# Cross-attention score stage split into four steps, with the end of the self-attention slot loop and the norm work of the cross-attention loop rescheduled around it

A Trainium2 kernel in Tile, reviewed for correctness before it was run.

## The reference

~~~python
import numpy as np
import jax
import jax.numpy as jnp
def _softmax(x, axis=-1):
    return jax.nn.softmax(x, axis=axis)
def _gelu(x):
    return jax.nn.gelu(x, approximate=True)
def _silu(x):
    return jax.nn.silu(x)
def _sigmoid(x):
    return jax.nn.sigmoid(x)
def _layernorm(x, axis=-1, eps=1e-05):
    m = jnp.mean(x, axis=axis, keepdims=True)
    v = jnp.var(x, axis=axis, keepdims=True)
    return (x - m) / jnp.sqrt(v + eps)
def _scatter_add(tgt, idx, src, axis=0):
    return tgt.at[idx].add(src)
def _segment_sum(src, seg, n):
    return jax.ops.segment_sum(src, seg, n)
kernel_name = 'mk_pixart_resid_d1_seqx_r4_b2ca75'
def setup_inputs(seed: int=0):
    np.random.seed(seed)
    _w = jnp.asarray
    def _rec_inputs():
        import jax
        import jax.numpy as jnp
        _rk = jax.random.key(seed)
        x = -0.0002928 + 1 * jax.random.normal(jax.random.fold_in(_rk, 1), (2, 1024, 256), jnp.float32)
        _lenS = 1024 - jax.random.randint(jax.random.fold_in(_rk, 7), (2,), 0, max(1, 1024 // 4) + 1, jnp.int32)
        _lenS2 = 77 - jax.random.randint(jax.random.fold_in(_rk, 8), (2,), 0, max(1, 77 // 4) + 1, jnp.int32)
        cond_1024 = 0.000887014 + 1.03683 * jax.random.normal(jax.random.fold_in(_rk, 11), (2, 256), jnp.float32)
        _ctx_1024P = jax.random.normal(jax.random.fold_in(_rk, 12), (2, 16, 256), jnp.float32)
        _ctx_1024c = jax.random.dirichlet(jax.random.fold_in(_rk, 512), 0.3 * jnp.ones((16,), jnp.float32), (2, 77))
        _ctx_1024t = jnp.einsum('bsk,bkd->bsd', _ctx_1024c, _ctx_1024P)
        _ctx_1024t = _ctx_1024t * jax.lax.rsqrt(jnp.mean(jnp.square(_ctx_1024t)) + 1e-12) * 0.953939
        ctx_1024 = -0.000761806 + 0.999296 * (_ctx_1024t + 0.3 * jax.random.normal(jax.random.fold_in(_rk, 612), (2, 77, 256), jnp.float32))
        return (x, cond_1024, ctx_1024)
    x, cond_1024, ctx_1024 = _rec_inputs()
    def _L0_xcond_setup():
        import jax, jax.numpy as jnp
        import numpy as np
        import math
        B, S, CTX, D, H, DH = (2, 512, 64, 256, 16, 64)
        INNER = H * DH
        DFF = 4 * D
        def layernorm(x, eps=1e-05):
            m = jnp.mean(x, axis=-1, keepdims=True)
            v = jnp.var(x, axis=-1, keepdims=True)
            return (x - m) * jax.lax.rsqrt(v + eps)
        def adaln(x, t, w, b):
            emb = t @ w + b
            scale, shift = jnp.split(emb, 2, axis=-1)
            return layernorm(x) * (1.0 + scale) + shift
        def mha(xq, ctx, wq, wk, wv, wo, bo):
            b, sq, _ = xq.shape
            sk = ctx.shape[1]
            q = (xq @ wq).reshape(b, sq, H, DH).transpose(0, 2, 1, 3)
            k = (ctx @ wk).reshape(b, sk, H, DH).transpose(0, 2, 1, 3)
            v = (ctx @ wv).reshape(b, sk, H, DH).transpose(0, 2, 1, 3)
            scores = jnp.einsum('bhqd,bhkd->bhqk', q, k) / math.sqrt(DH)
            attn = jax.nn.softmax(scores, axis=-1)
            out = jnp.einsum('bhqk,bhkd->bhqd', attn, v)
            out = out.transpose(0, 2, 1, 3).reshape(b, sq, INNER)
            return out @ wo + bo
        def glu_ff(x, w1, b1, w2, b2):
            u = x @ w1 + b1
            a, gate = jnp.split(u, 2, axis=-1)
            return a * jax.nn.gelu(gate, approximate=False) @ w2 + b2
        key = jax.random.key(seed)
        ks = jax.random.split(key, 24)
        s = 1.0 / math.sqrt(D)
        def n(k, shape, scale=1.0):
            return jax.random.normal(k, shape, dtype=jnp.float32) * scale
        return {'x': n(ks[0], (B, S, D)), 't': n(ks[1], (B, 1, D)), 'context': n(ks[2], (B, CTX, D)), 'attn1_wq': n(ks[3], (D, INNER), s), 'attn1_wk': n(ks[4], (D, INNER), s), 'attn1_wv': n(ks[5], (D, INNER), s), 'attn1_wo': n(ks[6], (INNER, D), s), 'attn1_bo': n(ks[7], (D,), 0.01), 'attn2_wq': n(ks[8], (D, INNER), s), 'attn2_wk': n(ks[9], (D, INNER), s), 'attn2_wv': n(ks[10], (D, INNER), s), 'attn2_wo': n(ks[11], (INNER, D), s), 'attn2_bo': n(ks[12], (D,), 0.01), 'ff_w1': n(ks[13], (D, 2 * DFF), s), 'ff_b1': n(ks[14], (2 * DFF,), 0.01), 'ff_w2': n(ks[15], (DFF, D), 1.0 / math.sqrt(DFF)), 'ff_b2': n(ks[16], (D,), 0.01), 'norm1_w': n(ks[17], (D, 2 * D), s), 'norm1_b': n(ks[18], (2 * D,), 0.01), 'norm2_w': n(ks[19], (D, 2 * D), s), 'norm2_b': n(ks[20], (2 * D,), 0.01), 'norm3_w': n(ks[21], (D, 2 * D), s), 'norm3_b': n(ks[22], (2 * D,), 0.01)}
    _L0_xcond_all = _L0_xcond_setup()
    _L0_xcond_in = {k: v for k, v in _L0_xcond_all.items() if k in ('attn1_wq', 'attn1_wk', 'attn1_wv', 'attn1_wo', 'attn1_bo', 'attn2_wq', 'attn2_wk', 'attn2_wv', 'attn2_wo', 'attn2_bo', 'ff_w1', 'ff_b1', 'ff_w2', 'ff_b2', 'norm1_w', 'norm1_b', 'norm2_w', 'norm2_b', 'norm3_w', 'norm3_b')}
    del _L0_xcond_all
    def _L0_ffn_setup():
        import jax, jax.numpy as jnp
        import numpy as np
        EPS = 1e-05
        def rmsnorm(x):
            return x * jax.lax.rsqrt(jnp.mean(x * x, axis=-1, keepdims=True) + EPS)
        def act_quant(x):
            scale = 127.0 / jnp.clip(jnp.max(jnp.abs(x), axis=-1, keepdims=True), 1e-05)
            q = jnp.clip(jnp.round(x * scale), -128.0, 127.0) / scale
            return x + jax.lax.stop_gradient(q - x)
        def weight_quant(w):
            scale = 1.0 / jnp.clip(jnp.mean(jnp.abs(w)), 1e-05)
            q = jnp.clip(jnp.round(w * scale), -1.0, 1.0) / scale
            return w + jax.lax.stop_gradient(q - w)
        def bitlinear(x, w, b):
            xq = act_quant(rmsnorm(x))
            wq = weight_quant(w)
            return jnp.einsum('bsd,fd->bsf', xq, wq) + b
        key = jax.random.key(seed)
        k0, k1, k2 = jax.random.split(key, 3)
        B, S, D, F = (2, 2048, 256, 1024)
        x = jax.random.normal(k0, (B, S, D), dtype=jnp.float32)
        w1 = jax.random.normal(k1, (F, D), dtype=jnp.float32) * (1.0 / np.sqrt(D))
        b1 = jnp.zeros((F,), dtype=jnp.float32)
        w2 = jax.random.normal(k2, (D, F), dtype=jnp.float32) * (1.0 / np.sqrt(F))
        b2 = jnp.zeros((D,), dtype=jnp.float32)
        return {'x': x, 'w1': w1, 'b1': b1, 'w2': w2, 'b2': b2}
    _L0_ffn_all = _L0_ffn_setup()
    _L0_ffn_in = {k: v for k, v in _L0_ffn_all.items() if k in ('w1', 'b1', 'w2', 'b2')}
    del _L0_ffn_all
    return {'x': x, 'cond_1024': cond_1024, 'ctx_1024': ctx_1024, 'L0_xcond_attn1_wq': _L0_xcond_in['attn1_wq'], 'L0_xcond_attn1_wk': _L0_xcond_in['attn1_wk'], 'L0_xcond_attn1_wv': _L0_xcond_in['attn1_wv'], 'L0_xcond_attn1_wo': _L0_xcond_in['attn1_wo'], 'L0_xcond_attn1_bo': _L0_xcond_in['attn1_bo'], 'L0_xcond_attn2_wq': _L0_xcond_in['attn2_wq'], 'L0_xcond_attn2_wk': _L0_xcond_in['attn2_wk'], 'L0_xcond_attn2_wv': _L0_xcond_in['attn2_wv'], 'L0_xcond_attn2_wo': _L0_xcond_in['attn2_wo'], 'L0_xcond_attn2_bo': _L0_xcond_in['attn2_bo'], 'L0_xcond_ff_w1': _L0_xcond_in['ff_w1'], 'L0_xcond_ff_b1': _L0_xcond_in['ff_b1'], 'L0_xcond_ff_w2': _L0_xcond_in['ff_w2'], 'L0_xcond_ff_b2': _L0_xcond_in['ff_b2'], 'L0_xcond_norm1_w': _L0_xcond_in['norm1_w'], 'L0_xcond_norm1_b': _L0_xcond_in['norm1_b'], 'L0_xcond_norm2_w': _L0_xcond_in['norm2_w'], 'L0_xcond_norm2_b': _L0_xcond_in['norm2_b'], 'L0_xcond_norm3_w': _L0_xcond_in['norm3_w'], 'L0_xcond_norm3_b': _L0_xcond_in['norm3_b'], 'L0_ffn_w1': _L0_ffn_in['w1'], 'L0_ffn_b1': _L0_ffn_in['b1'], 'L0_ffn_w2': _L0_ffn_in['w2'], 'L0_ffn_b2': _L0_ffn_in['b2']}
def reference(x, cond_1024, ctx_1024, L0_xcond_attn1_wq, L0_xcond_attn1_wk, L0_xcond_attn1_wv, L0_xcond_attn1_wo, L0_xcond_attn1_bo, L0_xcond_attn2_wq, L0_xcond_attn2_wk, L0_xcond_attn2_wv, L0_xcond_attn2_wo, L0_xcond_attn2_bo, L0_xcond_ff_w1, L0_xcond_ff_b1, L0_xcond_ff_w2, L0_xcond_ff_b2, L0_xcond_norm1_w, L0_xcond_norm1_b, L0_xcond_norm2_w, L0_xcond_norm2_b, L0_xcond_norm3_w, L0_xcond_norm3_b, L0_ffn_w1, L0_ffn_b1, L0_ffn_w2, L0_ffn_b2):
    import jax
    import jax.numpy as jnp
    def _L0_xcond_ref(x, t, context, attn1_wq, attn1_wk, attn1_wv, attn1_wo, attn1_bo, attn2_wq, attn2_wk, attn2_wv, attn2_wo, attn2_bo, ff_w1, ff_b1, ff_w2, ff_b2, norm1_w, norm1_b, norm2_w, norm2_b, norm3_w, norm3_b):
        import jax, jax.numpy as jnp
        import numpy as np
        import math
        B, S, CTX, D, H, DH = (2, 512, 64, 256, 16, 64)
        INNER = H * DH
        DFF = 4 * D
        def layernorm(x, eps=1e-05):
            m = jnp.mean(x, axis=-1, keepdims=True)
            v = jnp.var(x, axis=-1, keepdims=True)
            return (x - m) * jax.lax.rsqrt(v + eps)
        def adaln(x, t, w, b):
            emb = t @ w + b
            scale, shift = jnp.split(emb, 2, axis=-1)
            return layernorm(x) * (1.0 + scale) + shift
        def mha(xq, ctx, wq, wk, wv, wo, bo):
            b, sq, _ = xq.shape
            sk = ctx.shape[1]
            q = (xq @ wq).reshape(b, sq, H, DH).transpose(0, 2, 1, 3)
            k = (ctx @ wk).reshape(b, sk, H, DH).transpose(0, 2, 1, 3)
            v = (ctx @ wv).reshape(b, sk, H, DH).transpose(0, 2, 1, 3)
            scores = jnp.einsum('bhqd,bhkd->bhqk', q, k) / math.sqrt(DH)
            attn = jax.nn.softmax(scores, axis=-1)
            out = jnp.einsum('bhqk,bhkd->bhqd', attn, v)
            out = out.transpose(0, 2, 1, 3).reshape(b, sq, INNER)
            return out @ wo + bo
        def glu_ff(x, w1, b1, w2, b2):
            u = x @ w1 + b1
            a, gate = jnp.split(u, 2, axis=-1)
            return a * jax.nn.gelu(gate, approximate=False) @ w2 + b2
        h1 = adaln(x, t, norm1_w, norm1_b)
        x = mha(h1, h1, attn1_wq, attn1_wk, attn1_wv, attn1_wo, attn1_bo) + x
        h2 = adaln(x, t, norm2_w, norm2_b)
        x = mha(h2, context, attn2_wq, attn2_wk, attn2_wv, attn2_wo, attn2_bo) + x
        h3 = adaln(x, t, norm3_w, norm3_b)
        x = glu_ff(h3, ff_w1, ff_b1, ff_w2, ff_b2) + x
        return x
    def _L0_ffn_ref(x, w1, b1, w2, b2):
        import jax, jax.numpy as jnp
        import numpy as np
        EPS = 1e-05
        def rmsnorm(x):
            return x * jax.lax.rsqrt(jnp.mean(x * x, axis=-1, keepdims=True) + EPS)
        def act_quant(x):
            scale = 127.0 / jnp.clip(jnp.max(jnp.abs(x), axis=-1, keepdims=True), 1e-05)
            q = jnp.clip(jnp.round(x * scale), -128.0, 127.0) / scale
            return x + jax.lax.stop_gradient(q - x)
        def weight_quant(w):
            scale = 1.0 / jnp.clip(jnp.mean(jnp.abs(w)), 1e-05)
            q = jnp.clip(jnp.round(w * scale), -1.0, 1.0) / scale
            return w + jax.lax.stop_gradient(q - w)
        def bitlinear(x, w, b):
            xq = act_quant(rmsnorm(x))
            wq = weight_quant(w)
            return jnp.einsum('bsd,fd->bsf', xq, wq) + b
        h = bitlinear(x, w1, b1)
        h = jax.nn.gelu(h, approximate=False)
        return bitlinear(h, w2, b2)
    x = x + _L0_xcond_ref(_layernorm(x, axis=-1), cond_1024[:, None, :], ctx_1024, L0_xcond_attn1_wq, L0_xcond_attn1_wk, L0_xcond_attn1_wv, L0_xcond_attn1_wo, L0_xcond_attn1_bo, L0_xcond_attn2_wq, L0_xcond_attn2_wk, L0_xcond_attn2_wv, L0_xcond_attn2_wo, L0_xcond_attn2_bo, L0_xcond_ff_w1, L0_xcond_ff_b1, L0_xcond_ff_w2, L0_xcond_ff_b2, L0_xcond_norm1_w, L0_xcond_norm1_b, L0_xcond_norm2_w, L0_xcond_norm2_b, L0_xcond_norm3_w, L0_xcond_norm3_b)
    x = x + _L0_ffn_ref(_layernorm(x, axis=-1), L0_ffn_w1, L0_ffn_b1, L0_ffn_w2, L0_ffn_b2)
    return x
_drawn_inputs = setup_inputs
def setup_inputs(seed=0):
    import zlib
    import numpy as np
    out = dict(_drawn_inputs(seed))
    spreads = {'L0_ffn_b1': (0.0, 0.336), 'L0_ffn_b2': (0.0, 0.344)}
    factors = {'L0_xcond_attn1_bo': 8.0,
     'L0_xcond_attn2_bo': 8.0,
     'L0_xcond_ff_b1': 8.0,
     'L0_xcond_ff_b2': 22.551,
     'L0_xcond_norm1_b': 6.012,
     'L0_xcond_norm2_b': 23.505,
     'L0_xcond_norm3_b': 8.0}
    for name, (base, spread) in spreads.items():
        noise = np.random.default_rng([zlib.crc32(name.encode()), seed]).standard_normal(out[name].shape)
        drawn = base * np.exp(spread * noise) if base else spread * noise
        out[name] = jnp.asarray(drawn.astype(out[name].dtype))
    for name, factor in factors.items():
        out[name] = (out[name] * factor).astype(out[name].dtype)
    return out
~~~

## The kernel before

This version passed the check below.

Parts that the change does not touch are left out, as marked.

~~~python
from contextlib import ExitStack
import concourse.bass as bass
import concourse.tile as tile
from concourse import mybir
from concourse.masks import make_identity
from concourse._compat import with_exitstack
FP = mybir.dt.float32
BF = mybir.dt.bfloat16
I32 = mybir.dt.int32
AF = mybir.ActivationFunctionType
ALU = mybir.AluOpType
AX = mybir.AxisListType
ET = mybir.EngineType
P = 128
B, S, D = 2, 1024, 256
CTX = 77
H, DH = 16, 64
NP = H // 2
INNER = H * DH
DFF = 4 * D
F = 1024
NT = B * S // P
TB = S // P
DC = D // P
EPS = 1e-5
QSCALE = 1.0 / DH ** 0.5
MAGIC = 12582912.0
@with_exitstack
def block_kernel(ctx: ExitStack, tc: tile.TileContext, a: dict, out: bass.AP):
    nc = tc.nc
    PSUM = bass.MemoryType.PSUM
    def g(name):
        return a["L0_" + name]
    ps2 = ctx.enter_context(tc.tile_pool(name="ps2", bufs=2, space=PSUM))
    def two_banks(name):
        return ps2.tile([P, 1024], FP, tag="s", name=name)
    const = ctx.enter_context(tc.tile_pool(name="const", bufs=1))
    small = ctx.enter_context(tc.tile_pool(name="small", bufs=2))
    hpool = ctx.enter_context(tc.tile_pool(name="hT", bufs=2))
    w8 = ctx.enter_context(tc.tile_pool(name="w8", bufs=2))
    dram = ctx.enter_context(
        tc.tile_pool(name="dram", bufs=1, space=bass.MemoryType.DRAM)
    )
    r_sb = const.tile([P, NT, D], FP, name="r_sb")
    xv = a["x"].rearrange("b (t p) d -> p (b t) d", p=P)
    ident = const.tile([P, P], FP, name="ident")
    make_identity(nc, ident)
    ident_bf = const.tile([P, P], BF, name="ident_bf")
    nc.vector.tensor_copy(ident_bf, ident)
    ones = const.tile([P, P], FP, name="ones")
    nc.gpsimd.memset(ones, 1.0)
    NV = 32
    vecT = const.tile([P, NV], FP, name="vecT")
    scsh = const.tile([P, 3, 2, DC, B], FP, name="scsh")
    def load_row(name, n, pool=const):
        t = pool.tile([P, n], FP, name="row_" + name)
        nc.sync.dma_start(out=t, in_=g(name).partition_broadcast(P))
        return t
    def newton_rsqrt(dst, x, n):
        t = small.tile([P, n], FP, tag=f"nr{n}", name="nr")
# ... lines 61 to 71 left out
    class Norm:
        def __init__(self, n, b, xnp):
            self.n, self.b, self.xnp = n, b, xnp
            self.mv = small.tile([P, TB, 2], FP, tag="mv8", name="mv")
            self.r = small.tile([P, TB], FP, tag="r8", name="r8")
            self.nm = small.tile([P, TB], FP, tag="nm8", name="nm8")
            self.xn = {}
        def stats(self, t):
            st = small.tile([P, 6], FP, tag="st6", name="st")
            nc.vector.bn_stats(st, r_sb[:, self.b * TB + t, :])
            nc.vector.bn_aggr(self.mv[:, t, :], st)
        def root(self):
            w = small.tile([P, TB], FP, tag="w8", name="w8")
# ... lines 85 to 89 left out
        def centred(self, t):
            half = t // 4
            if t % 4 == 0:
                self.xn[half] = self.xnp.tile([P, 4, D], FP, tag="xn", name="xn")
# ... lines 94 to 97 left out
        def turned(self, half, c, bank):
            if half == 0 and c == 0:
                self.hT = hpool.tile([P, DC, S], FP, tag="hT", name=f"h{self.n}T_{self.b}")
# ... lines 101 to 112 left out
            )
    def add_row(t, n, row):
        v = r_sb[:, t : t + n, :]
        nc.gpsimd.tensor_tensor(v, v, row.unsqueeze(1).to_broadcast([P, n, D]), ALU.add)
    NU = B * NP * 2
    SLOTS = TB // 2
    LAG = 6
    gu_stack = ExitStack()
    gu = gu_stack.enter_context(tc.tile_pool(name="gu", bufs=2))
    with ExitStack() as sa:
        p1 = sa.enter_context(tc.tile_pool(name="self1", bufs=1))
        p2 = sa.enter_context(tc.tile_pool(name="self2", bufs=2))
        p3 = sa.enter_context(tc.tile_pool(name="self3", bufs=14))
        xnp = sa.enter_context(tc.tile_pool(name="xn1", bufs=2))
        psx = sa.enter_context(tc.tile_pool(name="psx", bufs=1, space=PSUM))
# ... lines 128 to 133 left out
        def load_pair(n):
            at = n % NP * P
            for held, w in ((wks, "wk"), (wqs, "wq")):
                held[n] = p2.tile([P, DC, P], FP, tag=w, name=w)
# ... lines 138 to 143 left out
        def load_wv(n):
            at = n % (NP // 2) * 256
            wvs[n] = p2.tile([P, DC, 256], FP, tag="wv", name="wv")
            nc.sync.dma_start(
# ... lines 148 to 150 left out
        def load_wo(n):
            at = n % (NP // 2) * 2
            wos[n] = p2.tile([P, 2, D], FP, tag="wo", name="wo")
            nc.sync.dma_start(
# ... lines 155 to 157 left out
        vec = p1.tile([NV, P], FP, name="vec")
        nw0 = p2.tile([P, DC, 2 * D], FP, tag="pacc", name="nw0")
        nw12 = w8.tile([P, 2, DC, 2 * D], FP, tag="aT", name="nw12")
        nw = [nw0, nw12[:, 0, :, :], nw12[:, 1, :, :]]
        ctx_sb = w8.tile([CTX, B, D], FP, tag="aT", name="ctx_sb")
# ... lines 163 to 194 left out
        bo2 = load_row("xcond_attn2_bo", D)
        ffb2 = load_row("xcond_ff_b2", D)
        nc.sync.dma_start(out=ctx_sb, in_=a["ctx_1024"].rearrange("b k d -> k b d"))
        def piece_bank(name):
            return psx.tile([P, 512], FP, tag="f", name=name)
        def project(b, pair, which, half):
            held, w = (qTs, wqs) if which == "q" else (kTs, wks)
            at = (b, pair)
            w = w[b * NP + pair]
            if half == 0:
                pool = w8 if which == "q" else p2
                held[at] = pool.tile([P, S], FP, tag=which + "T", name=which + "T")
            pp = piece_bank("pp")
            for c in range(DC):
                nc.tensor.matmul(
# ... lines 210 to 216 left out
            if which == "q":
                nc.scalar.mul(o, pp, QSCALE)
            else:
                nc.scalar.copy(o, pp)
        def values(b, grp, t):
            if t == 0:
                vs[b, grp] = w8.tile([P, TB, 2 * P], FP, tag="v", name="v")
            pp = piece_bank("pv1")
            for i in range(2):
                for c in range(DC):
                    nc.tensor.matmul(
                        pp[:, i * 256 : (i + 1) * 256],
                        lhsT=h1T[b][:, c, (t + i) * P : (t + i + 1) * P],
                        rhs=wvs[b * NP // 2 + grp][:, c, :],
                        start=(c == 0),
                        stop=(c == DC - 1),
                    )
            nc.scalar.copy(
                vs[b, grp][:, t : t + 2, :], pp.rearrange("p (t d) -> p t d", d=256)
            )
        def back_to_tokens(b, grp, t):
            aT = aTs[b, grp]
            po = piece_bank("po")
            for i in range(2):
                for pp in range(2):
                    nc.tensor.matmul(
                        po[:, i * D : (i + 1) * D],
                        lhsT=aT[:, pp, (t + i) * P : (t + i + 1) * P],
                        rhs=wos[b * NP // 2 + grp][:, pp, :],
                        start=(pp == 0),
                        stop=(pp == 1),
                    )
            rv = r_sb[:, b * TB + t : b * TB + t + 2, :]
            nc.vector.tensor_tensor(rv, po.rearrange("p (t d) -> p t d", d=D), rv, ALU.add)
        def place(u):
            return u // (2 * NP), u // 2 % NP, u % 2
        def scores(u, kb):
            b, pair, qh = place(u)
            sc = two_banks("sc")
            for j in range(2):
                rows = slice(j * DH, (j + 1) * DH)
                nc.tensor.matmul(
                    sc[:, j * 512 : (j + 1) * 512],
                    lhsT=kTs[b, pair][rows, kb * P : (kb + 1) * P],
                    rhs=qTs[b, pair][rows, qh * 512 : (qh + 1) * 512],
# ... lines 262 to 264 left out
            sT[u, kb] = p3.tile([P, 1024], FP, tag="sT", name="sT")
            return sc
        def running_max(u, kb, sc):
            if kb == 1:
                maccs[u] = p2.tile([P, 1024], FP, tag="macc", name="macc")
            if kb:
                old = sT[u, 0] if kb == 1 else maccs[u]
                nc.vector.tensor_tensor(maccs[u], old, sc, ALU.max)
        def max_transposed(u):
            mt = two_banks("mt")
            for i in range(8):
                at = slice(i * P, (i + 1) * P)
                nc.tensor.transpose(mt[:, at], maccs[u][:, at], ident)
            mcols[u] = small.tile([P, 8], FP, tag="mcol", name="mcol")
            nc.vector.tensor_reduce(
                mcols[u], mt.rearrange("q (n k) -> q n k", k=P), AX.X, ALU.max
            )
            del maccs[u]
        def max_everywhere(u):
            mbs[u] = psx.tile([P, 1024], FP, tag="mb", name="mb")
# ... lines 285 to 292 left out
        def exponential(u, kb):
            t = sT[u, kb]
            nc.scalar.activation(t, t, AF.Exp)
            if u == NU - 1:
                return
            if kb == 1:
                paccs[u] = p2.tile([P, 1024], FP, tag="pacc", name="pacc")
            if kb:
                old = sT[u, 0] if kb == 1 else paccs[u]
                nc.gpsimd.tensor_tensor(paccs[u], old, t, ALU.add)
        def times_v(u, kb):
            b, pair, qh = place(u)
            if kb == 0:
                pavs[u] = psx.tile([P, 512], FP, tag="av", name="pav")
            for j in range(2):
# ... lines 308 to 314 left out
                )
            del sT[u, kb]
        def home(u):
            b, pair, qh = place(u)
            return aTs[b, pair // 2][:, pair % 2, qh * 512 : (qh + 1) * 512]
        def evacuated(u):
            b, pair, qh = place(u)
            if pair % 2 == 0 and qh == 0:
                aTs[b, pair // 2] = w8.tile([P, 2, S], FP, tag="aT", name="aT")
            nc.scalar.copy(home(u), pavs.pop(u))
        def sums_by_ones(tot, src, start, stop):
            for j in range(2):
# ... lines 327 to 333 left out
        def summed(u):
            if u in paccs:
                tots[u] = two_banks("tot")
                sums_by_ones(tots[u], paccs.pop(u), True, True)
            rinvs[u] = p1.tile([P, 512], FP, tag="rinv", name="rinv")
            nc.scalar.copy(rinvs[u], tots.pop(u)[:, :512])
        def inverted(u, part):
            at = slice(part * P, (part + 1) * P)
            nc.vector.reciprocal(rinvs[u][:, at], rinvs[u][:, at])
        def normalised(u):
            nc.gpsimd.tensor_tensor(home(u), home(u), rinvs.pop(u), ALU.mult)
        h1T, mvs, rws, xns, pts = {}, {}, {}, {}, {}
        def first_stats(b, half):
            st = small.tile([P, 4, 6], FP, tag="st4", name="st")
            mv = mvs[b, half] = p1.tile([P, 4, 2], FP, tag="mv4", name="mv", bufs=4)
            rw = rws[b, half] = p1.tile([P, 3, 4], FP, tag="rw4", name="rw", bufs=4)
# ... lines 350 to 361 left out
        def first_xn(b, half, on_act):
            xn = xns[b, half] = xnp.tile([P, 4, D], FP, tag="xn", name="xn")
# ... lines 364 to 373 left out
        def first_turned(b, half):
            if b not in h1T:
                h1T[b] = hpool.tile([P, DC, S], FP, tag="hT", name=f"h1T_{b}")
# ... lines 377 to 400 left out
        def shift_scale(n):
            pe = piece_bank("pe")
            for oc in range(4):
                for c in range(DC):
# ... lines 405 to 418 left out
        HK = H * CTX
        HALF = HK // 2
        REST = HALF - 4 * P
        KB = B * CTX
        GU = 10 * D
        gd = [dram.tile([P, DC, HK], FP, name=f"gd{b}") for b in range(B)]
        ud = [dram.tile([HK, D], FP, name=f"ud{b}") for b in range(B)]
        cT = const.tile([P, DC, B, CTX], FP, name="cT")
        cross_home = [gu.tile([P, GU], FP, tag="gu", name=f"cw{i}") for i in range(2)]
        class CrossPair:
            def __init__(self, pair):
                self.pair = pair
                home, at = cross_home[pair % 2], 0
                def part(n):
                    nonlocal at
                    at += n
                    return home[:, at - n : at]
                self.w = {k: part(DC * P) for k in ("wk", "wv", "wq")}
                self.wo = part(D)
# ... lines 438 to 450 left out
            def keys_values(self):
                pk = piece_bank("pk2")
                for i, k in enumerate(("wk", "wv")):
                    for c in range(DC):
# ... lines 455 to 462 left out
            def queries_turned(self):
                pt = piece_bank("pt_wq")
                for c in range(DC):
                    at = slice(c * P, (c + 1) * P)
                    nc.tensor.transpose(pt[:, at], self.w["wq"][:, at], ident)
                nc.scalar.mul(self.wqT, pt[:, :D], QSCALE)
            def g_head(self, j):
                rows = slice(j * DH, (j + 1) * DH)
                pg = piece_bank("pg")
                for c in range(DC):
                    nc.tensor.matmul(
# ... lines 474 to 479 left out
                nc.scalar.copy(self.g, pg[:, : DC * KB])
                at = (2 * self.pair + j) * CTX
                gv = self.g.rearrange("p (c b k) -> p c b k", c=DC, b=B)
                for b in range(B):
                    nc.sync.dma_start(out=gd[b][:, :, at : at + CTX], in_=gv[:, :, b, :])
            def u_head(self, j):
                rows = slice(j * DH, (j + 1) * DH)
                pu = piece_bank("pu2")
                for b in range(B):
                    nc.tensor.matmul(
                        pu[:CTX, b * D : (b + 1) * D],
                        lhsT=self.kv[rows, KB + b * CTX : KB + (b + 1) * CTX],
                        rhs=self.wo[rows, :],
                        start=True,
                        stop=True,
                    )
                nc.scalar.copy(self.u[:CTX, :], pu[:CTX, :])
                at = (2 * self.pair + j) * CTX
                for b in range(B):
                    nc.sync.dma_start(
                        out=ud[b][at : at + CTX, :], in_=self.u[:CTX, b * D : (b + 1) * D]
                    )
        def context_turned():
            for b in range(B):
                pt = piece_bank("pt_c")
                for c in range(DC):
                    nc.tensor.transpose(
                        pt[:, c * P : c * P + CTX],
                        ctx_sb[:, b, c * P : (c + 1) * P],
                        ident[:CTX, :CTX],
                    )
                nc.vector.tensor_copy(
                    cT[:, :, b, :], pt[:, : DC * P].rearrange("p (c k) -> p c k", k=P)[:, :, :CTX]
                )
        Gs, Us = {}, {}
        def load_g(b):
            Gs[b] = gu.tile([P, GU], FP, tag="gu", name="G")[:, : DC * HK].rearrange(
# ... lines 517 to 519 left out
        def load_u(b):
            Us[b] = gu.tile([P, GU], FP, tag="gu", name="U").rearrange("p (c d) -> p c d", d=D)
            for half in range(2):
                at = half * HALF
                nc.sync.dma_start(
                    out=Us[b][:, half * 5 : half * 5 + 4, :],
                    in_=ud[b][at : at + 512, :].rearrange("(c p) d -> p c d", p=P),
                )
                nc.sync.dma_start(
                    out=Us[b][:REST, half * 5 + 4, :], in_=ud[b][at + 512 : at + HALF, :]
                )
        norms, prs2 = {}, {}
        HB = 4
        def cross_scores(n, half):
            b, qb = n // TB, n % TB
            hT = norms[1, b].hT
            sc = two_banks("sc2")
            for i in range(2):
                at = (half * 2 + i) * HB * CTX
                for c in range(DC):
                    nc.tensor.matmul(
                        sc[:, i * 512 : i * 512 + HB * CTX],
                        lhsT=hT[:, c, qb * P : (qb + 1) * P],
                        rhs=Gs[b][:, c, at : at + HB * CTX],
                        start=(c == 0),
                        stop=(c == DC - 1),
                    )
            sv = sc.rearrange("p (i x) -> p i x", i=2)[:, :, : HB * CTX].rearrange(
                "p i (h k) -> p i h k", k=CTX
            )
            m = small.tile([P, 2, HB], FP, tag="m8", name="m8")
            nc.vector.tensor_reduce(m, sv, AX.X, ALU.max)
            prs2[n, half] = p3.tile([P, 1024], FP, tag="sT", name="pr2")
            ph = prs2[n, half][:, :HALF].rearrange("p (h k) -> p h k", k=CTX)
            nc.vector.tensor_tensor(
                ph.rearrange("p (i h) k -> p i h k", i=2),
                sv,
                m.unsqueeze(3).to_broadcast([P, 2, HB, CTX]),
                ALU.subtract,
            )
            nc.scalar.activation(ph, ph, AF.Exp)
            tot = small.tile([P, 2 * HB], FP, tag="t8", name="t8")
            nc.vector.tensor_reduce(tot, ph, AX.X, ALU.add)
            nc.vector.reciprocal(tot, tot)
            nc.gpsimd.tensor_tensor(
                ph, ph, tot.unsqueeze(2).to_broadcast([P, 2 * HB, CTX]), ALU.mult
            )
        pT2s = {}
        def cross_turned(n, part):
            pt = psx.tile([P, 1024], FP, tag="mb", name="pt_a") if part == 0 else piece_bank("pt_b")
            i, w = 0, REST if part else P
            for half in range(2):
                for c in ([4] if part else range(4)):
                    nc.tensor.transpose(
                        pt[:w, i * P : (i + 1) * P],
                        prs2[n, half][:, c * P : c * P + w],
                        ident,
                    )
                    i += 1
            t = pT2s[n, part] = p3.tile([P, 1024], FP, tag="sT", name="pT2")
            if part == 0:
                nc.scalar.copy(t[:, :512], pt[:, :512])
                nc.vector.tensor_copy(t[:, 512:], pt[:, 512:])
            else:
                nc.scalar.copy(t[:w, : 2 * P], pt[:w, : 2 * P])
                del prs2[n, 0], prs2[n, 1]
        def cross_out(n):
            b = n // TB
            po = psx.tile([P, 512], FP, tag="av", name="po2")
            for half in range(2):
                for c in range(5):
                    part, i, w = (1, half, REST) if c == 4 else (0, half * 4 + c, P)
                    nc.tensor.matmul(
                        po[:, :D],
                        lhsT=pT2s[n, part][:w, i * P : (i + 1) * P],
                        rhs=Us[b][:w, half * 5 + c, :],
                        start=(half + c == 0),
                        stop=(half == 1 and c == 4),
                    )
            rv = r_sb[:, n, :]
            nc.vector.tensor_tensor(rv, po[:, :D], rv, ALU.add)
            del pT2s[n, 0], pT2s[n, 1]
        def norm_piece(n, b, half, c):
            norms[n, b].turned(half, c, piece_bank("pt_n"))
        def norm_begin(n, b):
            norms[n, b] = Norm(n, b, xnp)
        pieces, inner, extras = {}, {}, {}
        def at_slot(held, slot, *job):
            held.setdefault(slot, []).append(job)
        NG = B * NP // 2
        NS = NU * SLOTS
        for n in range(NG):
            b, grp = n // (NP // 2), n % (NP // 2)
            at = 4 * SLOTS * n
            for k in range(4):
                which, half = "kq"[k // 2], k % 2
                pieces[at + k if n else at + 4 + k] = (project, b, 2 * grp + 1, which, half)
                pieces[at + (25 if n < NG - 1 else 23) + k] = (back_to_tokens, b, grp, 2 * k)
                if n:
                    pieces[at + ((-9, -8, -3, -2) if n > 1 else (-8, -7, -3, -2))[k]] = (
                        project, b, 2 * grp, which, half
                    )
                pieces[at + (-1, 4, 5, 6)[k] if n else at + k] = (values, b, grp, 2 * k)
            if n + 1 < NG:
                at_slot(extras, at + 1, load_pair, 2 * n + 2)
# ... lines 625 to 630 left out
        extras[2] += [(first_y, 1, 0), (first_turned, 1, 0), (first_T, 1, 0), (first_root, 1, 1),
                      (first_xn, 1, 1, True)]
        extras[3] = [(first_y, 1, 1), (first_turned, 1, 1), (first_T, 1, 1), (add_row, TB, TB, bo1)]
        extras[4] = [(shift_scale, 1)]
        extras[5] = [(shift_scale, 2)]
        extras[6] = [(context_turned,)]
        crosses = [CrossPair(pair) for pair in range(NP)]
        slots = iter(range(9, NS, 2))
        for pair, x in enumerate(crosses):
            at_slot(extras, max(7, 12 * pair - 4), x.load)
            for job in ((x.keys_values,), (x.queries_turned,), (x.g_head, 0), (x.u_head, 0),
                        (x.g_head, 1), (x.u_head, 1)):
                at_slot(inner, next(slots), *job)
        first = 78
        at_slot(extras, first - 1, norm_begin, 1, 0)
        for t in range(TB):
            at_slot(extras, first + t, lambda t=t: norms[1, 0].stats(t))
            at_slot(extras, first + 9 + t, lambda t=t: norms[1, 0].centred(t))
            if t % 2:
                at_slot(extras, first + 18 + t, add_row, t - 1, 2, bo2)
        at_slot(extras, first + 8, lambda: norms[1, 0].root())
        for k in range(4):
            at_slot(inner, first + 18 + 2 * k, norm_piece, 1, 0, k // 2, k % 2)
        at_slot(extras, 112, load_g, 0)
        at_slot(extras, 112, load_u, 0)
        for slot, n, half in ((NS, 0, 0), (NS, 0, 1), (NS + 1, 1, 0), (NS + 2, 1, 1),
                              (NS + 3, 2, 0), (NS + 4, 2, 1)):
            at_slot(inner, slot, cross_scores, n, half)
        for n in range(2):
            for job in ((cross_turned, n, 0), (cross_turned, n, 1), (cross_out, n)):
                at_slot(inner, NS + 6 + n, *job)
        pv = psx.tile([P, 512], FP, tag="f", name="pv")
        nc.tensor.transpose(pv[:, :NV], vec, ident[:NV, :NV])
        nc.vector.tensor_copy(vecT, pv[:, :NV])
        first_stats(0, 0)
        first_root(0, 0)
        first_xn(0, 0, True)
# ... lines 668 to 678 left out
        first_T(0, 1)
        add_row(0, TB, bo1)
        for slot in range(NS + 11):
            u, q = slot // SLOTS, slot % SLOTS
            new = [(u, 2 * q + i, scores(u, 2 * q + i)) for i in range(2)] if slot < NS else []
            for v, kb, sc in new:
                nc.scalar.copy(sT[v, kb], sc)
            v = slot // SLOTS - 1 if q else slot // SLOTS - 2
            old = [(v, 2 * ((q - 1) % SLOTS) + i) for i in range(2)] if 0 <= v < NU else []
            for at in old:
                shifted(*at)
                exponential(*at)
            for v, kb, sc in new:
                running_max(v, kb, sc)
            if slot < NS:
                for job in inner.pop(slot, []):
                    job[0](*job[1:])
            w, k = (slot - LAG) // SLOTS, (slot - LAG) % SLOTS
            if 0 <= w < NU:
                for i in range(2):
                    if w == NU - 1:
                        if k + i == 0:
                            tots[w] = piece_bank("tot_last")
                        sums_by_ones(tots[w], sT[w, 2 * k + i], k + i == 0, k == SLOTS - 1 and i == 1)
                    times_v(w, 2 * k + i)
                if k == SLOTS - 1:
                    evacuated(w)
            if q == 0 and 0 <= u - 1 < NU:
                max_transposed(u - 1)
            if slot == NS + 5:
                summed(NU - 1)
                for part in range(4):
                    inverted(NU - 1, part)
                normalised(NU - 1)
            elif q == 2 and 0 <= u - 2 < NU - 1:
                summed(u - 2)
                inverted(u - 2, 0)
            elif q == 3 and 0 <= u - 2 < NU - 1:
                inverted(u - 2, 1)
                if u - 2 == NU - 2:
                    for part in range(2, 4):
                        inverted(u - 2, part)
                    normalised(u - 2)
            elif q == 0 and 0 <= u - 3 < NU - 2:
                inverted(u - 3, 2)
                inverted(u - 3, 3)
                normalised(u - 3)
            for job in extras.pop(slot, []):
                job[0](*job[1:])
            if slot >= NS:
                for job in inner.pop(slot, []):
                    job[0](*job[1:])
            if slot in pieces:
                pieces[slot][0](*pieces[slot][1:])
            if q == 0 and 0 <= u - 1 < NU:
                max_everywhere(u - 1)
        assert not extras and not inner and max(pieces) < NS + 11
        after = {}
        norm_begin(1, 1)
        for t in range(TB):
            at_slot(after, 3 if t < 4 else 4, lambda t=t: norms[1, 1].stats(t))
            at_slot(after, 5 if t < 4 else 6, lambda t=t: norms[1, 1].centred(t))
        at_slot(after, 4, lambda: norms[1, 1].root())
        for k in range(4):
            at_slot(after, 6 + k // 2, norm_piece, 1, 1, k // 2, k % 2)
            at_slot(after, 7, add_row, TB + 2 * k, 2, bo2)
        at_slot(after, 8, norm_begin, 2, 0)
        for t in range(TB):
            at_slot(after, 9 + t // 4, lambda t=t: norms[2, 0].stats(t))
            at_slot(after, 11 + t // 4, lambda t=t: norms[2, 0].centred(t))
            if t % 2:
                at_slot(after, 13, add_row, t - 1, 2, ffb2)
        at_slot(after, 10, lambda: norms[2, 0].root())
        for k in range(4):
            at_slot(after, 12 + k // 2, norm_piece, 2, 0, k // 2, k % 2)
        ffw1 = []
        for c in range(DC):
            t = w8.tile([P, 2 * DFF], FP, tag="v", name=f"ffw1_{c}")
            nc.sync.dma_start(out=t, in_=g("xcond_ff_w1")[c * P : (c + 1) * P, :])
            ffw1.append(t)
        ffw2 = w8.tile([P, DFF // P, D], FP, tag="aT", name="ffw2")
        nc.sync.dma_start(out=ffw2, in_=g("xcond_ff_w2").rearrange("(c p) n -> p c n", p=P))
        w1T = w8.tile([P, DC, F], BF, tag="qT", name="w1T")
        w2T = w8.tile([P, F // P, D], BF, tag="qT", name="w2T")
        raws = {}
        for name in ("w1", "w2"):
            raws[name] = [
                p2.tile([P, 1024], FP, tag="kT" if name == "w1" else "pacc", name="raw")
                for _ in range(2)
            ]
            for i in range(2):
                if name == "w1":
                    src = g("ffn_w1").rearrange("(c p) d -> p c d", p=P)[:, 4 * i : 4 * i + 4, :]
                    dst = raws[name][i].rearrange("p (c d) -> p c d", d=D)
                else:
                    src = g("ffn_w2")[i * P : (i + 1) * P, :]
                    dst = raws[name][i]
                nc.sync.dma_start(out=dst, in_=src)
        sws, wqs8 = {}, {}
        def ternary_scale(name):
            part = small.tile([P, 2], FP, tag="wpart", name="wpart")
# ... lines 780 to 783 left out
            nc.vector.tensor_tensor(part[:, 0:1], part[:, 0:1], part[:, 1:2], ALU.add)
            pm = piece_bank("pm")
            nc.tensor.matmul(pm[:, 0:1], lhsT=ones, rhs=part[:, 0:1], start=True, stop=True)
            sw = sws[name] = const.tile([P, 1], FP, name="sw_" + name)
            nc.vector.tensor_scalar(sw, pm[:, 0:1], 1.0 / (F * D), 1e-5, ALU.mult, ALU.max)
            inv = small.tile([P, 1], FP, tag="winv", name="winv")
            nc.vector.reciprocal(inv, sw)
            wqs8[name] = p2.tile([P, 2048], BF, tag="macc", name="wq")
# ... lines 792 to 801 left out
        def ternary_turned(name, k):
            wq = wqs8[name]
            pt = psx.tile([P, 8, P], BF, tag="f", name="pt_w")
            for i in range(8):
                if name == "w1":
                    at = i * D + k * P
                else:
                    at = i % 2 * F + (4 * k + i // 2) * P
                nc.tensor.transpose(pt[:, i, :], wq[:, at : at + P], ident_bf)
            if name == "w1":
                nc.scalar.copy(w1T[:, k, :], pt.rearrange("p f q -> p (f q)"))
            else:
                nc.scalar.copy(
                    w2T[:, 4 * k : 4 * k + 4, :].rearrange("p a d -> p (a d)"),
                    pt.rearrange("p f q -> p (f q)"),
                )
        for i, name in enumerate(("w1", "w2")):
            at_slot(after, 10 + i, ternary_scale, name)
            at_slot(after, 13 + i, ternary_round, name)
            at_slot(after, 14 + i, ternary_turned, name, 0)
            at_slot(after, 14 + i, ternary_turned, name, 1)
        for n in range(3, NT + 1):
            if n < NT:
                cross_scores(n, 0)
            cross_turned(n - 1, 0)
            if n < NT:
                cross_scores(n, 1)
                if n == TB - 1:
                    load_g(1)
            cross_turned(n - 1, 1)
            cross_out(n - 1)
            if n - 1 == TB - 1:
                load_u(1)
            for job in after.pop(n, []):
                job[0](*job[1:])
        for job in after.pop(NT + 1, []):
            job[0](*job[1:])
        assert not after
        h3T = [norms[2, 0].hT]
    gu_stack.close()
    pst = ctx.enter_context(tc.tile_pool(name="pst", bufs=2, space=PSUM))
    psa = ctx.enter_context(tc.tile_pool(name="psa", bufs=2, space=PSUM))
    def bank_t(shape=(P, 512), dt=FP, name="t"):
        return pst.tile(list(shape), dt, tag="t", name=name)
    def bank_a(name="acc"):
        return psa.tile([P, 512], FP, tag="a", name=name)
    sw1, sw2 = sws["w1"], sws["w2"]
    with tc.tile_pool(name="glu", bufs=2) as gp, tc.manual_schedule(engines={ET.PE}):
# ... lines 850 to 852 left out
        for t in range(TB):
            norm3.stats(t)
        norm3.root()
        for t in range(TB):
            norm3.centred(t)
        for t in range(0, TB, 2):
            add_row(TB + t, 2, ffb2)
        ov = out.rearrange("b (t p) d -> p (b t) d", p=P)
        class Piece:
            def __init__(self, t0, n):
                self.t0, self.n = t0, n
                self.gT = gp.tile([P, DFF // P, 512], FP, tag="gT", name="gT")
            def glu(self, f):
                n, b = self.n * P, self.t0 // TB
                at0 = self.t0 % TB * P
                pu = two_banks("pu")
                for k in range(2):
                    for c in range(DC):
# ... lines 871 to 878 left out
                ge = gp.tile([P, 512], FP, tag="ge", name="ge", bufs=3)
# ... lines 880 to 886 left out
            def glu_out(self, k):
                po = bank_a("po3")
                for i in range(2):
                    for f in range(DFF // P):
                        nc.tensor.matmul(
                            po[:, i * D : (i + 1) * D],
                            lhsT=self.gT[:, f, (k + i) * P : (k + i + 1) * P],
                            rhs=ffw2[:, f, :],
# ... lines 895 to 899 left out
                xw = gp.tile([P, 2, D], FP, tag="xw", name="xw")
                nc.sync.dma_start(out=xw, in_=xv[:, at : at + 2, :])
                nc.vector.tensor_tensor(rv, po.rearrange("p (t d) -> p t d", d=D), rv, ALU.add)
                nc.gpsimd.tensor_tensor(rv, xw, rv, ALU.add)
                if k + 2 == self.n:
                    self.inner_scales()
            def scales(self, am, sw, name):
                qs = small.tile([P, 4], FP, tag="qs" + name, name="qs")[:, : self.n]
                inv = small.tile([P, 4], FP, tag="inv" + name, name="inv")[:, : self.n]
# ... lines 909 to 911 left out
                nc.vector.tensor_scalar(inv, am, 1.0 / 127.0, sw, ALU.mult, ALU.mult)
                return qs, inv
            def integers(self, dst, src, scale):
                n = src.free_size()
                tmp = gp.tile([P, n], FP, tag=f"tmp{n}", name="tmp")
# ... lines 917 to 919 left out
            def inner_scales(self):
                n = self.n
                am = small.tile([P, 4], FP, tag="am1", name="am1")[:, :n]
                st = small.tile([P, 4, 6], FP, tag="st", name="st")
                mv = small.tile([P, 4, 2], FP, tag="mv", name="mv")
                r = small.tile([P, 4], FP, tag="r12", name="r12")[:, :n]
                w = small.tile([P, 4], FP, tag="w12", name="w12")[:, :n]
# ... lines 927 to 933 left out
                self.z = gp.tile([P, 4, D], FP, tag="z", name="z")
# ... lines 935 to 944 left out
                self.qz = gp.tile([P, 4, D], BF, tag="qz", name="qz")
                for i in range(n):
                    self.integers(self.qz[:, i, :], self.z[:, i, :], qs[:, i : i + 1])
                self.hg = gp.tile([P, 4, F], FP, tag="hg", name="hg", bufs=1)
                self.ssq = small.tile([P, 4], FP, tag="ssq", name="ssq")[:, :n]
                self.am2 = small.tile([P, 4], FP, tag="am2", name="am2")[:, :n]
            def turn_z(self):
# ... lines 952 to 957 left out
                self.zT = gp.tile([P, 4, DC, P], BF, tag="zT", name="zT")
                nc.scalar.copy(self.zT[:, : self.n], pt[:, : self.n])
            def inner(self, i):
                pu = two_banks("pu1")
                for half in range(2):
                    for c in range(DC):
# ... lines 964 to 975 left out
                sq = gp.tile([P, F], BF, tag="sq", name="sq", bufs=1)
# ... lines 977 to 980 left out
                if i + 1 == self.n:
                    rms = small.tile([P, 4], FP, tag="rms", name="rms")[:, : self.n]
# ... lines 983 to 988 left out
                    for k in range(self.n):
                        self.qh[k] = gp.tile([P, F // P, P], BF, tag="qh", name="qh", bufs=4)
# ... lines 991 to 995 left out
            def turn_h(self, i):
# ... lines 997 to 1000 left out
                self.hqT[i] = gp.tile([P, F // P, P], BF, tag="hqT", name="hqT")
# ... lines 1002 to 1019 left out
        PIECES = [(0, 4), (4, 4), (8, 4), (12, 2), (14, 2)]
# ... lines 1021 to 1054 left out
_X = ["attn1_wq", "attn1_wk", "attn1_wv", "attn1_wo", "attn1_bo",
# ... lines 1056 to 1058 left out
_INS = (["x", "cond_1024", "ctx_1024"] + ["L0_xcond_" + n for n in _X]
        + ["L0_ffn_w1", "L0_ffn_b1", "L0_ffn_w2", "L0_ffn_b2"])
def kernel(**inputs):
# ... lines 1062 to 1068 left out
    for name in _INS:
        v = _np.ascontiguousarray(inputs[name])
        arrays[f"in_{name}_dram"] = v
        args[name] = nc.dram_tensor(
            f"in_{name}_dram", v.shape, _mybir.dt.from_np(v.dtype), kind="ExternalInput"
        ).ap()
    o = nc.dram_tensor("out_0_dram", (B, S, D), FP, kind="ExternalOutput").ap()
# ... lines 1076 to 1080 left out
~~~

## The change

The change splits `cross_scores` into matmul, shift, exponential and divide steps, and takes the residual add out of `cross_out`. The steps of neighbouring half blocks can then be interleaved with the last self-attention unit and with one another, so that no engine's in-order queue waits on a chain that has just begun. The last group's `back_to_tokens` moves to the free two-bank PSUM slots. The norm statistics are spread more evenly over the cross-attention iterations.

~~~diff
--- before.py
+++ after.py
@@ -235,9 +235,10 @@
                 vs[b, grp][:, t : t + 2, :], pp.rearrange("p (t d) -> p t d", d=256)
             )
         def back_to_tokens(b, grp, t):
             aT = aTs[b, grp]
-            po = piece_bank("po")
+            last = (b, grp) == (B - 1, NP // 2 - 1)
+            po = two_banks("po_last")[:, :512] if last else piece_bank("po")
             for i in range(2):
                 for pp in range(2):
                     nc.tensor.matmul(
                         po[:, i * D : (i + 1) * D],
@@ -527,9 +528,9 @@
                 )
                 nc.sync.dma_start(
                     out=Us[b][:REST, half * 5 + 4, :], in_=ud[b][at + 512 : at + HALF, :]
                 )
-        norms, prs2 = {}, {}
+        norms, prs2, scs2 = {}, {}, {}
         HB = 4
         def cross_scores(n, half):
             b, qb = n // TB, n % TB
             hT = norms[1, b].hT
@@ -543,8 +544,11 @@
                         rhs=Gs[b][:, c, at : at + HB * CTX],
                         start=(c == 0),
                         stop=(c == DC - 1),
                     )
+            scs2[n, half] = sc
+        def cross_shifted(n, half):
+            sc = scs2.pop((n, half))
             sv = sc.rearrange("p (i x) -> p i x", i=2)[:, :, : HB * CTX].rearrange(
                 "p i (h k) -> p i h k", k=CTX
             )
             m = small.tile([P, 2, HB], FP, tag="m8", name="m8")
@@ -556,9 +560,13 @@
                 sv,
                 m.unsqueeze(3).to_broadcast([P, 2, HB, CTX]),
                 ALU.subtract,
             )
+        def cross_exp(n, half):
+            ph = prs2[n, half][:, :HALF]
             nc.scalar.activation(ph, ph, AF.Exp)
+        def cross_divided(n, half):
+            ph = prs2[n, half][:, :HALF].rearrange("p (h k) -> p h k", k=CTX)
             tot = small.tile([P, 2 * HB], FP, tag="t8", name="t8")
             nc.vector.tensor_reduce(tot, ph, AX.X, ALU.add)
             nc.vector.reciprocal(tot, tot)
             nc.gpsimd.tensor_tensor(
@@ -595,11 +603,13 @@
                         rhs=Us[b][:w, half * 5 + c, :],
                         start=(half + c == 0),
                         stop=(half == 1 and c == 4),
                     )
+            del pT2s[n, 0], pT2s[n, 1]
+            return po
+        def cross_added(n, po):
             rv = r_sb[:, n, :]
             nc.vector.tensor_tensor(rv, po[:, :D], rv, ALU.add)
-            del pT2s[n, 0], pT2s[n, 1]
         def norm_piece(n, b, half, c):
             norms[n, b].turned(half, c, piece_bank("pt_n"))
         def norm_begin(n, b):
             norms[n, b] = Norm(n, b, xnp)
@@ -652,14 +662,10 @@
         for k in range(4):
             at_slot(inner, first + 18 + 2 * k, norm_piece, 1, 0, k // 2, k % 2)
         at_slot(extras, 112, load_g, 0)
         at_slot(extras, 112, load_u, 0)
-        for slot, n, half in ((NS, 0, 0), (NS, 0, 1), (NS + 1, 1, 0), (NS + 2, 1, 1),
-                              (NS + 3, 2, 0), (NS + 4, 2, 1)):
-            at_slot(inner, slot, cross_scores, n, half)
-        for n in range(2):
-            for job in ((cross_turned, n, 0), (cross_turned, n, 1), (cross_out, n)):
-                at_slot(inner, NS + 6 + n, *job)
+        tail = {NS: [(0, 0)], NS + 1: [(0, 1)], NS + 2: [(1, 0)], NS + 3: [(1, 1)],
+                NS + 4: [(2, 0)], NS + 5: [(2, 1)]}
         pv = psx.tile([P, 512], FP, tag="f", name="pv")
         nc.tensor.transpose(pv[:, :NV], vec, ident[:NV, :NV])
         nc.vector.tensor_copy(vecT, pv[:, :NV])
         first_stats(0, 0)
@@ -684,16 +690,24 @@
             for v, kb, sc in new:
                 nc.scalar.copy(sT[v, kb], sc)
             v = slot // SLOTS - 1 if q else slot // SLOTS - 2
             old = [(v, 2 * ((q - 1) % SLOTS) + i) for i in range(2)] if 0 <= v < NU else []
+            for job in inner.pop(slot, []):
+                job[0](*job[1:])
+            if slot > NS:
+                for at in tail.get(slot, []):
+                    cross_scores(*at)
             for at in old:
                 shifted(*at)
                 exponential(*at)
             for v, kb, sc in new:
                 running_max(v, kb, sc)
-            if slot < NS:
-                for job in inner.pop(slot, []):
-                    job[0](*job[1:])
+            if slot > NS:
+                for at in tail.get(slot, []):
+                    cross_shifted(*at)
+                    cross_exp(*at)
+                for at in tail.get(slot - 1, []):
+                    cross_divided(*at)
             w, k = (slot - LAG) // SLOTS, (slot - LAG) % SLOTS
             if 0 <= w < NU:
                 for i in range(2):
                     if w == NU - 1:
@@ -724,34 +738,43 @@
                 inverted(u - 3, 3)
                 normalised(u - 3)
             for job in extras.pop(slot, []):
                 job[0](*job[1:])
-            if slot >= NS:
-                for job in inner.pop(slot, []):
-                    job[0](*job[1:])
+            if slot == NS:
+                cross_scores(0, 0)
+                max_everywhere(u - 1)
+                cross_shifted(0, 0)
+                cross_exp(0, 0)
+            if slot in (NS + 6, NS + 7):
+                n = slot - NS - 6
+                cross_turned(n, 0)
+                cross_turned(n, 1)
+                cross_added(n, cross_out(n))
             if slot in pieces:
                 pieces[slot][0](*pieces[slot][1:])
-            if q == 0 and 0 <= u - 1 < NU:
+            if q == 0 and 0 <= u - 1 < NU - 1:
                 max_everywhere(u - 1)
         assert not extras and not inner and max(pieces) < NS + 11
         after = {}
         norm_begin(1, 1)
         for t in range(TB):
-            at_slot(after, 3 if t < 4 else 4, lambda t=t: norms[1, 1].stats(t))
-            at_slot(after, 5 if t < 4 else 6, lambda t=t: norms[1, 1].centred(t))
-        at_slot(after, 4, lambda: norms[1, 1].root())
+            at_slot(after, 3 + t // 3, lambda t=t: norms[1, 1].stats(t))
+        at_slot(after, 5, lambda: norms[1, 1].root())
+        for t in range(TB):
+            at_slot(after, 5 + t // 4, lambda t=t: norms[1, 1].centred(t))
         for k in range(4):
             at_slot(after, 6 + k // 2, norm_piece, 1, 1, k // 2, k % 2)
             at_slot(after, 7, add_row, TB + 2 * k, 2, bo2)
         at_slot(after, 8, norm_begin, 2, 0)
         for t in range(TB):
-            at_slot(after, 9 + t // 4, lambda t=t: norms[2, 0].stats(t))
-            at_slot(after, 11 + t // 4, lambda t=t: norms[2, 0].centred(t))
+            at_slot(after, 8 + t // 2, lambda t=t: norms[2, 0].stats(t))
+        at_slot(after, 12, lambda: norms[2, 0].root())
+        for t in range(TB):
+            at_slot(after, 12 + t // 4, lambda t=t: norms[2, 0].centred(t))
             if t % 2:
-                at_slot(after, 13, add_row, t - 1, 2, ffb2)
-        at_slot(after, 10, lambda: norms[2, 0].root())
+                at_slot(after, 14, add_row, t - 1, 2, ffb2)
         for k in range(4):
-            at_slot(after, 12 + k // 2, norm_piece, 2, 0, k // 2, k % 2)
+            at_slot(after, 13 + k // 2, norm_piece, 2, 0, k // 2, k % 2)
         ffw1 = []
         for c in range(DC):
             t = w8.tile([P, 2 * DFF], FP, tag="v", name=f"ffw1_{c}")
             nc.sync.dma_start(out=t, in_=g("xcond_ff_w1")[c * P : (c + 1) * P, :])
@@ -822,17 +845,26 @@
             at_slot(after, 14 + i, ternary_turned, name, 1)
         for n in range(3, NT + 1):
             if n < NT:
                 cross_scores(n, 0)
+                cross_shifted(n, 0)
             cross_turned(n - 1, 0)
             if n < NT:
+                cross_exp(n, 0)
+                cross_divided(n, 0)
                 cross_scores(n, 1)
+                cross_shifted(n, 1)
                 if n == TB - 1:
                     load_g(1)
             cross_turned(n - 1, 1)
-            cross_out(n - 1)
+            if n < NT:
+                cross_exp(n, 1)
+            po = cross_out(n - 1)
             if n - 1 == TB - 1:
                 load_u(1)
+            if n < NT:
+                cross_divided(n, 1)
+            cross_added(n - 1, po)
             for job in after.pop(n, []):
                 job[0](*job[1:])
         for job in after.pop(NT + 1, []):
             job[0](*job[1:])
~~~

## The check

The check is the build for the chip, then a run in the instruction-level simulator with its race detector on. The run must end, and the outputs must be finite and agree with the reference within bounds. The ways it can end:

A. it passes
B. a data race: two accesses to the same memory (SBUF, PSUM or DRAM) that nothing orders, a PSUM bank conflict among them
C. a semaphore race: a wait that different increments can meet, or an increment or clear that is not ordered with a wait and can change what the wait sees
D. deadlock or hang: instructions wait on each other for ever, whether the build finds the cycle, the simulator stops, or the run times out
E. NaN or inf turns up in an output or on the way
F. wrong values: finite, but they differ from the reference by more than the check allows
G. a read of memory that was never written or still holds another tile's data, or an access out of bounds
H. the build refuses the kernel: no space, an operand or instruction that the hardware rules do not allow, or a check of the builder such as low-precision accumulation
I. the chip stops the program with an error

## The review, before the run

Constants: NU = 32, SLOTS = 4, NS = 128, LAG = 6, TB = 8. PSUM is full as before: tag "s" 2×2 banks, "mb" 2, "f" 1, "av" 1. The diff adds no pool or tag, so space is unchanged.

**PSUM tag "s" (2 slots).** From slot 128 the order of first writes is:
- `mt`(31), then sc(0,0) in slot 128
- sc(0,1) in slot 129
- sc(1,0), then `tot`(30), in slot 130
- sc(1,1), sc(2,0), sc(2,1) in slots 131 to 133
- `po_last` four times in slots 135 to 138

Each tile's last reader is emitted before the next tile of the tag. That reader is the reduce into `mcols`, `cross_shifted`, the copy into `rinvs`, or the add into `r_sb`. At most one is live in code order, so no slot cycle arises. In the later loop each `cross_scores` is followed at once by its `cross_shifted`.

**Tag "mb" (1 slot).** `max_everywhere(31)` now runs inside `if slot == NS`. The general call is narrowed to `u - 1 < NU - 1`, so unit 31 is neither skipped nor done twice. Slot 128's `shifted(30,6..7)`, the last reads of `mbs[30]`, come earlier in the slot. `shifted(31,·)` runs in slots 129 to 132, and `pt_a` takes the tag in slot 134.

**Tag "f" (1 slot).** `tot_last` lives from slot 130 to `summed(31)` in slot 133. The visible `pieces` resume at 135, and `pt_b` comes in 134. The `inner` jobs, now ahead of `shifted`, end at slot 103. They share no data with `shifted`, `exponential` or `running_max`.

**Tag "av" (1 slot).** `evacuated(31)` is in slot 133 and the first `po2` in 134. In the later loop `cross_added(n - 1, po)` precedes the next `cross_out`. Holding `po` in a Python variable is harmless: `Gs` and `norms` likewise keep references to tiles whose slots rotate.

**SBUF tag "sT" (14 slots).** After slot 127, 12 are live (8 of unit 31, 4 of unit 30). Slot 128 goes to 10, then 11 with prs2(0,0). Slot 129 goes to 12, then 10. From there it falls to 6 by the end of 133. The later loop peaks at 6.

**Order of the four steps.** `tail.get(slot - 1)` gives `cross_divided` (0,0) in 129 through (2,1) in 134. `cross_turned(0)` is in 134, `cross_turned(1)` in 135, and `cross_turned(2)` at n = 3. Every half is divided before it is transposed. `scs2.pop((n, half))` is met exactly once per key. The slice `[:, :HALF]` for the exponential covers the same 616 columns.

**Norm schedule, batch 1.** Stats run at 3, 4 and 5. At 5 the queue order is stats 6 and 7, root, centred 0 to 3; centred 4 to 7 run at 6 ahead of `norm_piece`. The `bo2` rows are added at 7, after all centring. `cross_scores(8, 0)` reads hT at n = 8.

**Norm schedule, n = 2.** `norm_begin` is queued first at 8, by which time `cross_added(7)` has been emitted. Stats run 8 to 11, root 12, centring 12 and 13, turning 13 and 14, and `ffb2` at 14. Tag "xn" needs two slots and has two. The slot for h3T is free after `cross_scores(7, 1)`.

**G and U reloads.** `load_g(1)` follows `cross_scores(7, 1)`, and `load_u(1)` follows `cross_out(7)`. Both are emitted after the last reader of the slot they reuse.

**`po_last`.** The two column groups run one after the other in one bank with the same start flags as before. The slice is 512 wide and the rearrange matches.

**Numerics.** The arithmetic and its order per element are unchanged.

The place that deserves the least trust is slots 128 to 133, where score tiles, `tot`(30), `tot_last` and the last `mb` overlap while part of the helper code is not shown. The counts above close it as far as the shown code allows.

Chances: A 0.91, B 0.01, C 0.01, D 0.03, E 0.005, F 0.015, G 0.01, H 0.005, I 0.005.

Forecast: A.

## The result

The version passed the check. It also gave the right result on a Trainium2 chip.

## An earlier try

An earlier version of this change read memory that it had not written, or went out of bounds:

~~~text
RuntimeError: Attempt to read data for sbuf tensor nm8_5493 (id: 561) accessed memory that's uninitialized
~~~

From that version to this one:

~~~diff
--- before.py
+++ after.py
@@ -752,31 +752,32 @@
             if slot in pieces:
                 pieces[slot][0](*pieces[slot][1:])
             if q == 0 and 0 <= u - 1 < NU - 1:
                 max_everywhere(u - 1)
         assert not extras and not inner and max(pieces) < NS + 11
         after = {}
         norm_begin(1, 1)
         for t in range(TB):
             at_slot(after, 3 + t // 3, lambda t=t: norms[1, 1].stats(t))
-            at_slot(after, 5 + (t + 2) // 4, lambda t=t: norms[1, 1].centred(t))
         at_slot(after, 5, lambda: norms[1, 1].root())
-        after[5].insert(2, after[5].pop())
+        for t in range(TB):
+            at_slot(after, 5 + t // 4, lambda t=t: norms[1, 1].centred(t))
         for k in range(4):
             at_slot(after, 6 + k // 2, norm_piece, 1, 1, k // 2, k % 2)
             at_slot(after, 7, add_row, TB + 2 * k, 2, bo2)
         at_slot(after, 8, norm_begin, 2, 0)
         for t in range(TB):
             at_slot(after, 8 + t // 2, lambda t=t: norms[2, 0].stats(t))
+        at_slot(after, 12, lambda: norms[2, 0].root())
+        for t in range(TB):
             at_slot(after, 12 + t // 4, lambda t=t: norms[2, 0].centred(t))
             if t % 2:
                 at_slot(after, 14, add_row, t - 1, 2, ffb2)
-        at_slot(after, 11, lambda: norms[2, 0].root())
         for k in range(4):
             at_slot(after, 13 + k // 2, norm_piece, 2, 0, k // 2, k % 2)
         ffw1 = []
         for c in range(DC):
             t = w8.tile([P, 2 * DFF], FP, tag="v", name=f"ffw1_{c}")
             nc.sync.dma_start(out=t, in_=g("xcond_ff_w1")[c * P : (c + 1) * P, :])
             ffw1.append(t)
         ffw2 = w8.tile([P, DFF // P, D], FP, tag="aT", name="ffw2")
         nc.sync.dma_start(out=ffw2, in_=g("xcond_ff_w2").rearrange("(c p) n -> p c n", p=P))
~~~

## Why

**Norm queue of batch 1.** An earlier try decides this place. `at_slot` appends, and each list runs in order. In that try `5 + (t + 2) // 4` put `centred` 0 and 1 in trip 5, 2 to 5 in trip 6, and 6 and 7 in trip 7.

The loop appended `centred(0)` and `centred(1)` to `after[5]` first, then `stats(6)` and `stats(7)`, and `root` came last. `after[5].insert(2, after[5].pop())` moved `root` to index 2. The list became centred 0, centred 1, root, stats 6, stats 7.

Two `centred` calls therefore stood ahead of the `root` of their own Norm, and `root` stood ahead of two of its `stats`. Dependencies follow the code's order of accesses, so a read with no earlier write has nothing to wait for. The tool named `nm8_5493`, a tile of the tag that `Norm.__init__` makes for `self.nm`.

The other Norm that the try rescheduled was in order: stats in 8 to 11, `root` in 11 after the last stats, centring from 12. The fault thus falls on `norms[1, 1]`.

In this version `centred` has its own loop after `at_slot(after, 5, lambda: norms[1, 1].root())`. `after[5]` is stats 6, stats 7, root, centred 0 to 3. Centred 4 to 7 open trip 6, ahead of `norm_piece`.

**Norm queue of `norms[2, 0]`.** Stats run in 8 to 11, and `after[12]` starts with `root`. `norm_begin` is queued at 8 before the first stats, and `cross_added(7)` is emitted at n = 8 before `after.pop(8)`. The `ffb2` rows wait until 14, after the last centring in 13. Adding them before stats would change the normalised values (not run).

**Four steps of a half block.** The entry in `tail.get(slot - 1)` is divided one slot after its exponential, so (0, 1) is divided in slot 130 and (2, 1) in 134. `cross_turned` of block 0 comes in 134. Had a division been emitted between the two `cross_turned` calls of its block, part 0 would have read undivided exponentials, giving finite wrong values; after the second call its lookup in `prs2` would fail, since part 1 deletes the entries (not run).

**PSUM tag "s", two slots.** In slot 130, sc(1, 0) is read by `cross_shifted` before `summed(30)` takes its tile. `po_last` takes four tiles in slots 135 to 138 (112 + 23 + k), after sc(2, 1) was read in 133.

**PSUM tags "av" and "mb", one slot each.** `cross_added(n - 1, po)` stands before the next trip's `cross_out`. `max_everywhere(31)` now runs only in the `slot == NS` block, because the general call is bounded by `NU - 1`. It follows `shifted(30, ·)` and precedes `shifted(31, ·)` in slot 129.

**SBUF tag "sT", 14 slots.** Twelve tiles are live after slot 127. The count reaches 12 again in slot 129 and falls to 6 by the end of 133.

**Not settled.** No run shown fails on the slot or PSUM orders, so their margins rest on counting. The bodies of `root` and `centred` are partly left out, so why the tool named `nm8` rather than `r8` is open. Nothing shown tells whether the change saves time.

## On a chip

The version also gave the right result on a Trainium2 chip, so correctness is not left to the simulator alone. The Trainium skill's page "PSUM — Partial Sum Buffer" says that two engines in one bank and quadrant at once raise an error or return wrong data; the chip result shows no sign of it. Speed on the chip rests on nothing shown.

## The review in hindsight

The review was right. The step that matters most is its reading of the queue lists in append order: "At 5 the queue order is stats 6 and 7, root, centred 0 to 3". The earlier try failed on exactly that order, with two centrings ahead of the root. The same check on the second Norm, "Stats run 8 to 11, root 12, centring 12 and 13", is also borne out by the lines.

The counts of tags "s" and "sT" agree with a recount: 12 tiles after slot 127, 11 at the end of 128, a peak of 12 in 129, and 6 at the end of 133.

One judgement is worth adjusting. It named slots 128 to 133 as the place that "deserves the least trust", whereas the only shown failure of this change sat in the `after` queues. Those lists get their order from the order of the `at_slot` calls, and the review did not say what a swapped pair there would do.

## What to carry to other kernels

When jobs are put into per-trip lists, write out each list in append order and check that every producer stands ahead of its consumers, including within one trip. Moving an entry by a fixed index, as with `insert(2, ...)`, depends on what the list holds at that moment, so recount it whenever the loops that fill the list change. Automatic dependencies order a read after an earlier write in the code; they cannot supply a write that comes later, and the earlier try here ended as an uninitialised read.
